# A change to a kernel

A Trainium2 kernel in Tile for eight cores. Each change is traced through the code before it is run; then its result is given, and at the end why.

## The inputs

From the reference program:

~~~python
kernel_name = 'mk_adj_resnorm_d4_adj_r2_50ebd6'
~~~

The reference program's inputs, by name, type and shape, before any split over the cores:

~~~text
x: bfloat16 [2048, 256]
adj: bfloat16 [2048, 2048]
L0_gnn_t: bfloat16 [1]
L0_gnn_weight: bfloat16 [256, 256]
L2_gnn_Wq: bfloat16 [256, 2048]
L2_gnn_Wk: bfloat16 [256, 2048]
L2_gnn_Wv: bfloat16 [256, 2048]
L2_gnn_Wout: bfloat16 [2048, 256]
L3_gnn_weight: bfloat16 [256, 256]
L3_gnn_bias: bfloat16 [256]
~~~

## The kernel

This version passes the check below.

~~~python
import numpy as np
import ml_dtypes
import concourse.bass as bass
import concourse.tile as tile
from concourse import mybir
BF = mybir.dt.bfloat16
F32 = mybir.dt.float32
ALU = mybir.AluOpType
ACTF = mybir.ActivationFunctionType
GROUPS = [list(range(8))]
EPS = 1e-5
ORD = [(rh, 2 * c2 + cc_) for c2 in range(4) for rh in range(2) for cc_ in range(2)]
ESHIFT = 40.0
INV_LO, INV_HI = 1e-30, 2e-9
def input_shard_spec():
    return {"L2_gnn_Wout": (("core_a", "core_b", "hbm"), None)}
def kernel(tc, ins, outs):
    nc = tc.nc
    out = outs[0]
    sel_np = np.zeros((128, 2, 4, 128), np.float32)
    for p in range(128):
        for b in range(2):
            for j in range(4):
                sel_np[p, b, j, 64 * b + 4 * (p % 16) + j] = 1.0
    sel_np = sel_np.reshape(128, 1024).astype(ml_dtypes.bfloat16)
    sel_d = nc.inline_tensor(sel_np, name="sel_c")
    def dep(later, earlier):
        tc.add_manual_dep(later.ins, earlier.ins.name,
                          mybir.DependencyInfo(mybir.DependencyClass.Sync, mybir.DependencyReason.DATA),
                          reason="dma order")
    with tc.sbuf_pool(name="sb", bufs=1) as sb, tc.sbuf_pool(name="wk", bufs=3) as wk, \
            tc.psum_pool(name="ps", bufs=1) as ps:
        def T(shape, name, dt=BF, tag=None):
            return sb.tile(shape, dt, name=name, tag=tag or name)
        def bank(tag, dt=F32, bufs=1):
            return ps.tile([128, 512] if dt == F32 else [128, 1024], dt, name=f"bank_{tag}", tag=tag, bufs=bufs)
        pid = nc.sync.partition_id()
        ident = T([128, 128], "ident")
        adjR = [T([128, 2048], f"adjR{t}", tag="r3" + "ab"[t]) for t in range(2)]
        xs = T([128, 2, 8, 256], "xs", tag="r0")
        xo = T([128, 2, 256], "xo")
        W0 = T([128, 2, 256], "W0")
        W3 = T([128, 2, 256], "W3")
        tt = T([128, 1], "tt")
        Wq = T([128, 2, 2048], "Wq")
        Wk = T([128, 2, 2048], "Wk")
        Wv = T([128, 2, 2048], "Wv", tag="r4")
        Wo = T([128, 2, 256], "Wo")
        sel = T([128, 2, 4, 128], "sel")
        biasb = T([128, 256], "biasb")
        adj = ins["adj"]
        x = ins["x"]
        xv = x[:, :].rearrange("(p h c) d -> p h c d", h=2, c=8)
        nc.scalar.dma_start(out=xs[:, 0, 0:4], in_=xv[:, 0, 0:4])
        nc.scalar.dma_start(out=xs[:, 0, 4:6], in_=xv[:, 0, 4:6])
        aown = adj[bass.ds(pid * 256, 256), :].rearrange("(p t) m -> t p m", t=2)
        xown = x[bass.ds(pid * 256, 256), :].rearrange("(p t) m -> p t m", t=2)
        for nt in range(2):
            nc.sync.dma_start(out=adjR[nt][:], in_=aown[nt])
        nc.sync.dma_start(out=xs[:, 0, 6:8], in_=xv[:, 0, 6:8])
        nc.sync.dma_start(out=xs[:, 1], in_=xv[:, 1])
        nc.sync.dma_start(out=tt[:], in_=ins["L0_gnn_t"][None, :].to_broadcast([128, 1]))
        nc.sync.dma_start(out=xo[:], in_=xown)
        nc.sync.dma_start(out=W0[:], in_=ins["L0_gnn_weight"][:, :].rearrange("(k p) e -> p k e", p=128))
        wvv = ins["L2_gnn_Wv"][:, :].rearrange("(k p) e -> p k e", p=128)
        nc.sync.dma_start(out=Wv[:, :, 0:1024], in_=wvv[:, :, 0:1024])
        nc.sync.dma_start(out=Wv[:, :, 1024:2048], in_=wvv[:, :, 1024:2048])
        nc.sync.dma_start(out=Wo[:], in_=ins["L2_gnn_Wout"][:, :].rearrange("(k p) e -> p k e", p=128))
        wkv = ins["L2_gnn_Wk"][:, :].rearrange("(k p) e -> p k e", p=128)
        nc.sync.dma_start(out=Wk[:, :, 0:512], in_=wkv[:, :, 0:512])
        wqv = ins["L2_gnn_Wq"][:, :].rearrange("(k p) (v t e) -> t p k v e", p=128, v=4, t=2)
        Wqv = Wq[:].rearrange("p k (v t e) -> p t k v e", v=4, t=2)
        def load_wq(t):
            return [nc.sync.dma_start(out=Wqv[:, t, k], in_=wqv[t][:, k]) for k in range(2)]
        late1 = load_wq(0)
        late1.append(nc.sync.dma_start(out=W3[:], in_=ins["L3_gnn_weight"][:, :].rearrange("(k p) e -> p k e", p=128)))
        late1.append(nc.sync.dma_start(out=Wk[:, :, 512:2048], in_=wkv[:, :, 512:2048]))
        x1s = T([128, 2, 258], "x1s")
        x1g = [T([128, 8, 258], f"x1g{t}", tag=f"rx{t}") for t in range(2)]
        ETo = T([128, 4, 16, 64], "ETo", tag="r5")
        ETg = [T([128, 8, 16, 64], f"ETg{q}") for q in range(4)]
        recvP = T([128, 8, 256], "recvP")
        recvA = T([128, 4, 256], "recvA")
        recvB = T([128, 4, 256], "recvB")
        x3s = T([128, 2, 256], "x3s")
        x3g = [T([128, w, 256], f"x3g{t}") for t, w in enumerate((8, 4, 4))]
        hs = T([128, 2, 256], "hs")
        cen = T([128, 2, 256], "cen")
        W3c = T([128, 2, 256], "W3c")
        epsb = T([128, 1], "epsb", F32)
        ys = T([128, 2, 256], "ys")
        yg = [T([128, 8, 256], f"yg{t}") for t in range(2)]
        wz = T([128, 512], "wz", tag="partB")
        nc.vector.memset(wz[:], 0.0)
        pw = bank("M")
        for _ in range(10):
            nc.tensor.matmul(pw[:], lhsT=wz[:, 0:128], rhs=wz[:], start=True, stop=True)
        mhalf = T([128, 2], "mhalf", F32)
        phalf = T([128, 2], "phalf", F32)
        esh = T([128, 1], "esh", F32)
        ones = T([128, 1], "ones")
        onesf = T([128, 1], "onesf", F32)
        ones2 = T([128, 128], "ones2")
        nc.gpsimd.memset(ones2[:], 1.0)
        nc.gpsimd.affine_select(out=ident[:], in_=ones2[:], pattern=[[1, 128]], compare_op=ALU.is_equal, fill=0.0,
                                base=0, channel_multiplier=-1)
        nc.gpsimd.memset(epsb[:], EPS)
        junk = T([128, 1], "junk", F32)
        nc.scalar.preload_act_table_set("natural_log_exp_and_others")
        nc.gpsimd.memset(mhalf[:], -0.5)
        nc.gpsimd.memset(phalf[:], 0.5)
        nc.gpsimd.memset(esh[:], ESHIFT)
        nc.gpsimd.memset(ones[:], 1.0)
        nc.gpsimd.memset(onesf[:], 1.0)
        nc.gpsimd.memset(x1s[:, :, 256:257], 1.0)
        nc.gpsimd.memset(x1s[:, :, 257:258], 0.0)
        nc.gpsimd.memset(cen[:], -1.0 / 256.0)
        for k in range(2):
            blk = cen[:, k, k * 128:k * 128 + 128]
            nc.gpsimd.tensor_tensor(blk, blk, ident[:], ALU.add)
        ttf = T([128, 1], "ttf", F32)
        omt = T([128, 1], "omt", F32)
        def vec_copy(o, i):
            nc.vector.tensor_copy(o, i)
        def act_copy(o, i):
            nc.scalar.copy(o, i)
        def stats_a(v, lo=0, hi=128):
            st = wk.tile([128, 6], F32, name="ln_st")
            mv = wk.tile([128, 2], F32, name="ln_mv")
            rstd = wk.tile([128, 1], F32, name="ln_rstd")
            nc.vector.bn_stats(st[lo:hi], v)
            nc.vector.bn_aggr(mv[lo:hi], st[lo:hi])
            nc.vector.tensor_scalar(rstd[lo:hi], mv[lo:hi, 1:2], EPS, None, ALU.add)
            def fin():
                nc.gpsimd.tensor_tensor(rstd[lo:hi], rstd[lo:hi], mhalf[lo:hi, 0:1], ALU.pow)
                return mv[lo:hi, 0:1], rstd[lo:hi]
            return fin
        def rsq(rstd, var):
            nc.scalar.activation(rstd, var, ACTF.Ln, bias=epsb[:])
            nc.scalar.activation(rstd, rstd, ACTF.Exp, scale=-0.5)
        def stats_l(v):
            st = wk.tile([128, 6], F32, name="ln_st")
            mv = wk.tile([128, 2], F32, name="ln_mv")
            rstd = wk.tile([128, 1], F32, name="ln_rstd")
            nc.vector.bn_stats(st[:], v)
            nc.vector.bn_aggr(mv[:], st[:])
            rsq(rstd[:], mv[:, 1:2])
            return mv[:, 0:1], rstd[:]
        def stats_s(v, lo=0, hi=128, eps=None):
            st = wk.tile([128, 6], F32, name="ln_st")
            mv = wk.tile([128, 2], F32, name="ln_mv")
            rstd = wk.tile([128, 1], F32, name="ln_rstd")
            nc.vector.bn_stats(st[lo:hi], v)
            nc.vector.bn_aggr(mv[lo:hi], st[lo:hi])
            nc.scalar.activation(rstd[lo:hi], mv[lo:hi, 1:2], ACTF.Abs_reciprocal_sqrt, bias=epsb[lo:hi] if eps is None else eps)
            return mv[lo:hi, 0:1], rstd[lo:hi]
        def norm(o, v, m, r):
            return nc.vector.tensor_scalar(o, v, m, r, ALU.subtract, ALU.mult)
        shared = [g[:] for g in x1g] + [e[:] for e in ETg] + [recvP[:], recvA[:], recvB[:]] + [g[:] for g in x3g] + [g[:] for g in yg]
        with tc.collective(replica_groups=GROUPS, shared_outs=shared, sems=17) as cc:
            sem = list(cc.sems)
            def gather(dst, src, pat, **kw):
                s = sem.pop(0)
                r = cc.remote_dma_broadcast_einops(dst, src, remote_sem=s, repeat=pat, **kw)
                cc.wait_inc(s, 16, acquire=[dst])
                return cc.last_trigger
            def exchange(dst, src):
                s = sem.pop(0)
                cc.remote_dma_broadcast_einops(dst, src, remote_sem=s, rearrange="R (S i) j d -> S (R i) j d")
                cc.wait_inc(s, 16, acquire=[dst])
            def exchange_rows(dst, srcs):
                s = sem.pop(0)
                for q, src in enumerate(srcs):
                    cc.remote_dma_broadcast_einops(dst[64 * q:64 * q + 64], src, remote_sem=s, rearrange="R (S i) j d -> S (i j) R d")
                cc.wait_inc(s, 16 * len(srcs), acquire=[dst])
            ET = mybir.EngineType
            with tc.manual_schedule(engines={ET.PE, ET.DVE, ET.Activation, ET.Pool}):
                adjT = T([128, 16, 256], "adjT", tag="rA")
                adjTv = adjT[:].rearrange("p (a r b) n -> p r a b n", a=4, r=2)
                adjTi = adjT[:].rearrange("p (g e k t) n -> p t e g k n", g=2, e=2, k=2)
                cnt = T([128, 2], "cnt", F32)
                rcnt = T([128, 2], "rcnt", F32)
                inc = T([128, 2, 2048], "inc", tag="r2")
                sd = T([128, 2, 128], "sd", tag="x3T")
                sB = T([128, 256], "sB", tag="ys")
                xoT = T([128, 2, 256], "xoT")
                W0s = T([128, 2, 2, 256], "W0s", tag="Wvo")
                zT = T([128, 2, 256], "zT")
                pz = [bank(f"O{i}") for i in range(4)]
                def adj_tr(nt, rh, ev, lo=0, hi=4):
                    pt = bank("M", BF) if (nt, rh) == (0, 1) else bank("A", BF, 3)
                    for c in range(2 * lo, 2 * hi):
                        nc.tensor.transpose(pt[:, c * 128:c * 128 + 128], adjR[nt][:, 8 * rh + c::16], ident[:])
                    return lambda: ev(adjTv[:, rh, lo:hi, :, nt * 128:nt * 128 + 128],
                                      pt[:, 256 * lo:256 * hi].rearrange("p (a b n) -> p a b n", a=hi - lo, b=2))
                def count(nt):
                    nc.vector.tensor_scalar(inc[:, nt, :], adjR[nt][:, :], 0.0, 0.0, ALU.is_gt, ALU.add,
                                            accum_out=cnt[:, nt:nt + 1])
                    nc.vector.tensor_scalar(rcnt[:, nt:nt + 1], cnt[:, nt:nt + 1], 1e-24, None, ALU.max)
                    nc.gpsimd.tensor_tensor(rcnt[:, nt:nt + 1], rcnt[:, nt:nt + 1], mhalf[:, 0:1], ALU.pow)
                def scale_d(nt):
                    nc.vector.tensor_scalar(sd[:, nt, :], ident[:], rcnt[:, nt:nt + 1], None, ALU.mult)
                def scale_b():
                    pb = bank("A", F32, 3)[:, 0:256]
                    nc.tensor.matmul(pb, lhsT=ones2[:], rhs=sd[:].rearrange("p t n -> p (t n)"), start=True, stop=True)
                    act_copy(sB[:], pb)
                def inc_mask(t):
                    nc.vector.tensor_scalar(incT[t][:].rearrange("p (g e k) n -> p (g e k) n", g=2, e=2),
                                            adjT[:, t::2, :], 0.0, None, ALU.is_gt)
                def inc_half(t, e):
                    return incT[t][:].rearrange("p (g e k) n -> p e g k n", g=2, e=2)[:, e]
                def inc_mul(eng, t, e, g):
                    o = inc_half(t, e)[:, g]
                    eng.tensor_tensor(o, o, sB[:, None, :].to_broadcast([128, 2, 256]), ALU.mult)
                def inc_add(eng, t, e, g):
                    o = inc_half(t, e)[:, g]
                    eng.tensor_tensor(o, o, adjTi[:, t, e, g], ALU.add)
                def l0(nt, rh, c0=0, c1=8):
                    for c in range(c0, c1):
                        for dt in range(2):
                            nc.tensor.matmul(pz[2 * nt + dt][:, 0:128], lhsT=xs[:, rh, c, dt * 128:dt * 128 + 128],
                                             rhs=adjT[:, ORD.index((rh, c)), nt * 128:nt * 128 + 128],
                                             start=(rh == 0 and c == 0), stop=(rh == 1 and c == 7))
                def z_out(nt):
                    sl = slice(nt * 128, nt * 128 + 128)
                    vec_copy(zT[:, 0, sl], pz[2 * nt][:, 0:128])
                    act_copy(zT[:, 1, sl], pz[2 * nt + 1][:, 0:128])
                def y_mm(nt, tag):
                    py = bank(tag)
                    nc.tensor.matmul(py[:, 0:256], lhsT=ident[:], rhs=xo[:, nt, :], start=True, stop=False)
                    for k, a in enumerate((xoT, zT)):
                        for dt in range(2):
                            nc.tensor.matmul(py[:, 0:256], lhsT=a[:, dt, nt * 128:nt * 128 + 128], rhs=W0s[:, k, dt, :],
                                             start=False, stop=(k + dt == 2))
                    return py
                def exp_adj(q, lo=0, hi=16):
                    nc.scalar.activation(ETo[:, q, lo:hi], adjT[:, lo:hi, 64 * q:64 * q + 64], ACTF.Exp, scale=2.0, bias=esh[:])
                def mask_adj(q):
                    eq = wk.tile([128, 16, 64], BF, name="eq", bufs=1)
                    nc.vector.tensor_scalar(eq[:], adjT[:, :, 64 * q:64 * q + 64], 0.0, None, ALU.not_equal)
                    nc.vector.tensor_tensor(ETo[:, q], ETo[:, q], eq[:], ALU.mult)
                gat = []
                def send_e(q):
                    for lo, hi in ([(0, 4), (4, 16)] if q == 0 else [(0, 16)]):
                        gat.append(gather(ETg[q][:, :, lo:hi, :], ETo[:, q, lo:hi, :], "R p k i -> S p R k i"))
                WvT = None
                def wvt(c2, ev):
                    pt = bank("A", BF, 3) if c2 < 3 else bank("M", BF)
                    for cc_ in range(2):
                        c = 2 * c2 + cc_
                        for dpt in range(2):
                            for dt in range(2):
                                o = cc_ * 512 + dpt * 256 + dt * 128
                                nc.tensor.transpose(pt[:, o:o + 128],
                                                    Wv[:, dt, c * 256 + dpt * 128:c * 256 + dpt * 128 + 128], ident[:])
                    ev(WvT[:, 2 * c2:2 * c2 + 2], pt[:].rearrange("p (c a b) -> p c a b", c=2, a=2))
                def wvo_at(dt, c2):
                    if c2 < 2:
                        return Wvo[:, dt, c2]
                    return Wv[:, dt, 512 * c2:512 * c2 + 512].rearrange("p (c e) -> p c e", c=2)
                def wvo(c2, dt, pw, ev):
                    for cc_ in range(2):
                        c = 2 * c2 + cc_
                        for dpt in range(2):
                            nc.tensor.matmul(pw[:, cc_ * 256:cc_ * 256 + 256], lhsT=WvT[:, c, dpt, dt * 128:dt * 128 + 128],
                                             rhs=Wo[:, dpt, :], start=(dpt == 0), stop=(dpt == 1))
                    ev(wvo_at(dt, c2), pw[:].rearrange("p (c e) -> p c e", c=2))
                def send_x1(t):
                    for e in range(2):
                        gather(x1g[t][:, 4 * e:4 * e + 4, :], x1s[e::2, t, :], "R (i k) d -> S (R i) k d", sizes={"k": 4})
                e0 = [adj_tr(0, 0, act_copy, 2 * h, 2 * h + 2) for h in range(2)]
                e1 = adj_tr(0, 1, vec_copy)
                e0[0]()
                e0[1]()
                count(0)
                e1()
                l0(0, 0, 0, 4)
                e2 = [adj_tr(1, 0, act_copy, 2 * h, 2 * h + 2) for h in range(2)]
                e2[0]()
                e2[1]()
                e3 = adj_tr(1, 1, vec_copy)
                count(1)
                scale_d(0)
                e3()
                l0(0, 0, 4, 8)
                l0(1, 0)
                incT = [T([128, 8, 256], f"incT{h}", tag="r3" + "ab"[h]) for h in range(2)]
                scale_d(1)
                inc_mask(0)
                nc.gpsimd.tensor_copy(ttf[:], tt[:])
                nc.gpsimd.tensor_scalar(omt[:], ttf[:], -1.0, 1.0, ALU.mult, ALU.add)
                l0(0, 1, 0, 2)
                scale_b()
                inc_mul(nc.vector, 0, 0, 0)
                inc_add(nc.gpsimd, 0, 0, 0)
                nc.vector.tensor_scalar(W0s[:, 1], W0[:], ttf[:], None, ALU.mult)
                nc.vector.tensor_scalar(W0s[:, 0], W0[:], omt[:], None, ALU.mult)
                inc_mul(nc.vector, 0, 0, 1)
                inc_add(nc.gpsimd, 0, 0, 1)
                l0(0, 1, 2, 4)
                pt = bank("A", BF, 3)
                for dt in range(2):
                    for nt in range(2):
                        nc.tensor.transpose(pt[:, dt * 256 + nt * 128: dt * 256 + nt * 128 + 128],
                                            xo[:, nt, dt * 128:dt * 128 + 128], ident[:])
                l0(0, 1, 4, 8)
                act_copy(xoT[:], pt[:, 0:512].rearrange("p (a b) -> p a b", a=2))
                z_out(0)
                exp_adj(0)
                inc_mul(nc.vector, 0, 1, 0)
                l0(1, 1, 0, 3)
                y0 = y_mm(0, "M")
                l0(1, 1, 3, 8)
                m0, r0 = stats_l(y0[:, 0:256])
                inc_mul(nc.vector, 0, 1, 1)
                z_out(1)
                inc_add(nc.gpsimd, 0, 1, 0)
                ln0 = norm(x1s[:, 0, 0:256], y0[:, 0:256], m0, r0)
                send_x1(0)
                WvT = T([128, 8, 2, 256], "WvT", tag="r0")
                wvt(0, act_copy)
                y1 = y_mm(1, "O0")
                inc_add(nc.vector, 0, 1, 1)
                m1, r1 = stats_l(y1[:, 0:256])
                inc_mask(1)
                wvt(1, act_copy)
                ln1 = norm(x1s[:, 1, 0:256], y1[:, 0:256], m1, r1)
                send_x1(1)
                for d in late1:
                    dep(d, ln1)
                wvt(2, act_copy)
                wvt(3, act_copy)
                Wvo = T([128, 2, 2, 2, 256], "Wvo")
                inc_mul(nc.vector, 1, 0, 0)
                inc_add(nc.gpsimd, 1, 0, 0)
                inc_mul(nc.vector, 1, 0, 1)
                inc_add(nc.vector, 1, 0, 1)
                inc_mul(nc.vector, 1, 1, 0)
                inc_mul(nc.vector, 1, 1, 1)
                inc_add(nc.vector, 1, 1, 0)
                inc_add(nc.vector, 1, 1, 1)
                for q in range(1, 3):
                    exp_adj(q)
                mask_adj(0)
                send_e(0)
                x2o = T([128, 2, 256], "x2o")
                x2T = T([128, 2, 256], "x2T")
                rdeg = T([128, 2], "rdeg", F32)
                p1 = [bank(f"O{1 + nt}") for nt in range(2)]
                for t in range(2):
                    for e in range(2):
                        for nt in range(2):
                            for k in (0, 2, 1, 3):
                                nc.tensor.matmul(p1[nt][:, 0:257], lhsT=inc_half(t, e)[:, k % 2, k // 2, nt * 128:nt * 128 + 128],
                                                 rhs=x1g[t][:, 4 * e + k, 0:257], start=(t + e + k == 0), stop=(t + e + k == 5))
                evs = []
                for c2, dt, tag in ((0, 0, "O3"), (0, 1, "M"), (1, 0, "O0"), (1, 1, "A"), (2, 0, "O3")):
                    if len(evs) == 4:
                        evs[0]()
                    wvo(c2, dt, bank(tag, F32, 3 if tag == "A" else 1), lambda o, i: evs.append(lambda: act_copy(o, i)))
                lns = []
                for nt in range(2):
                    v = wk.tile([128, 256], F32, name="v")
                    lns.append((v, p1[nt], *[wk.tile([128, w], F32, name=nm) for w, nm in ((6, "ln_st"), (2, "ln_mv"), (1, "ln_rstd"))]))
                def l1_ops(nt):
                    v, p, st, mv, rstd = lns[nt]
                    nc.vector.reciprocal(rdeg[:, nt:nt + 1], p[:, 256:257])
                    yield
                    nc.vector.scalar_tensor_tensor(v[:], p[:, 0:256], rdeg[:, nt:nt + 1], x1s[:, nt, 0:256], ALU.mult, ALU.add)
                    yield
                    nc.vector.bn_stats(st[:], v[:])
                    yield
                    nc.vector.bn_aggr(mv[:], st[:])
                    yield
                    rsq(rstd[:], mv[:, 1:2])
                    yield
                    norm(x2o[:, nt, :], v[:], mv[:, 0:1], rstd[:])
                    yield
                ga, gb = l1_ops(0), l1_ops(1)
                for g in (ga, ga, ga, gb, ga, gb, ga):
                    next(g)
                evs[1]()
                for g in (gb, gb, gb, ga, gb):
                    next(g)
                evs[2]()
                evs[3]()
                evs[4]()
                x2p = []
                def x2_tr(nt):
                    pt = bank("A", BF, 3)
                    for dt in range(2):
                        nc.tensor.transpose(pt[:, dt * 128:dt * 128 + 128], x2o[:, nt, dt * 128:dt * 128 + 128], ident[:])
                    vec_copy(x2T[:, :, nt * 128:nt * 128 + 128], pt[:, 0:256].rearrange("p (a b) -> p a b", a=2))
                x2_tr(0)
                w21 = []
                wvo(2, 1, bank("M"), lambda o, i: w21.append((o, i)))
                x2_tr(1)
                act_copy(*w21[0])
                wvo(3, 0, bank("O0"), act_copy)
                adjC = None
                def center_w_mm():
                    pw = bank("O0")
                    for dt in range(2):
                        for k in range(2):
                            nc.tensor.matmul(pw[:, dt * 256:dt * 256 + 256], lhsT=cen[:, k, dt * 128:dt * 128 + 128],
                                             rhs=W3[:, k, :], start=(k == 0), stop=(k == 1))
                    return lambda: act_copy(W3c[:], pw[:].rearrange("p (a b) -> p a b", a=2))
                KT = [T([128, 8, 256], f"KT{t}", tag="r3" + "ab"[t]) for t in range(2)]
                QT = T([128, 2, 2048], "QT", tag="r2")
                Vp = [T([128, 8, 257], f"Vp{rh}", tag=f"rx{rh}") for rh in range(2)]
                for rh in range(2):
                    nc.gpsimd.memset(Vp[rh][:, :, 256:257], 1.0)
                def proj_t(W, dst, c2, dpt, ev):
                    pk = bank("A", F32, 3)
                    for cc_ in range(2):
                        c = 2 * c2 + cc_
                        for dt in range(2):
                            nc.tensor.matmul(pk[:, cc_ * 256:cc_ * 256 + 256],
                                             lhsT=W[:, dt, c * 256 + dpt * 128:c * 256 + dpt * 128 + 128],
                                             rhs=x2T[:, dt, :], start=(dt == 0), stop=(dt == 1))
                    ev(dst[dpt][:, 2 * c2:2 * c2 + 2, :], pk[:].rearrange("p (c r) -> p c r", c=2))
                def proj_q(q, dpt, ev):
                    pk = bank("A", F32, 3)
                    for v in range(4):
                        c = 2 * v + q // 2
                        for dt in range(2):
                            nc.tensor.matmul(pk[:, v * 128:v * 128 + 128],
                                             lhsT=Wq[:, dt, c * 256 + dpt * 128:c * 256 + dpt * 128 + 128],
                                             rhs=x2T[:, dt, :].rearrange("p (t r h u) -> p h t r u", t=2, r=8, h=2)[:, q % 2],
                                             start=(dt == 0), stop=(dt == 1))
                    ev(QT[:, dpt, q * 512:q * 512 + 512].rearrange("p (x t v) -> p v t x", t=2, v=4),
                       pk[:].rearrange("p (v t x) -> p v t x", v=4, t=2))
                def proj_v(c2, rh, ev):
                    pk = bank("A", F32, 3)
                    for dt in range(2):
                        nc.tensor.matmul(pk[:], lhsT=x2T[:, dt, rh * 128:rh * 128 + 128], rhs=wvo_at(dt, c2), start=(dt == 0), stop=(dt == 1))
                    ev(Vp[rh][:, 2 * c2:2 * c2 + 2, 0:256], pk[:].rearrange("p (c e) -> p c e", c=2))
                partA = None
                partB = T([128, 4, 256], "partB")
                x3o = T([128, 256], "x3o", F32)
                xb = T([128, 2, 256], "xb")
                x3T = T([128, 2, 128], "x3T")
                rd0 = T([128, 1], "rd0", F32)
                vT = [T([128, 2, 64], f"vT{q}") for q in (2, 3)]
                dis = T([128, 2], "dis", F32)
                deg = T([128, 2], "deg", F32)
                sdeg = T([128, 2], "sdeg", F32)
                epsd = T([128, 2], "epsd", F32)
                bs = T([128, 2, 256], "bs")
                def rows(q):
                    return q // 2, 64 * (q % 2), 64 * (q % 2) + 64
                def add_heads(pm, q):
                    rv = recvB if q == 3 else recvA
                    nc.tensor.matmul(pm[:, 0:256], lhsT=ident[:], rhs=x2o[:, 1, :], start=True, stop=False)
                    for j in range(4):
                        nc.tensor.matmul(pm[:, 0:256], lhsT=sel[:, q % 2, j, :], rhs=rv[:, j, :], start=False, stop=(j == 3))
                def add_heads_t(q, pts, ev):
                    b = q - 2
                    rv = recvB if b else recvA
                    rc = slice(64 * b, 64 * b + 64)
                    for dt in range(2):
                        dc = slice(dt * 128, dt * 128 + 128)
                        nc.tensor.matmul(pts[dt], lhsT=x2o[:, 1, dc], rhs=ident[:, rc], start=True, stop=False)
                        for j in range(4):
                            nc.tensor.matmul(pts[dt], lhsT=rv[:, j, dc], rhs=sel[:, b, j, rc], start=False, stop=(j == 3))
                    for dt in range(2):
                        ev(vT[b][:, dt, :], pts[dt])
                def residual(lo, hi, nt, v, m, r):
                    rs = wk.tile([128, 1], F32, name="rs")
                    nc.vector.tensor_tensor(rs[lo:hi], r, sdeg[lo:hi, nt:nt + 1], ALU.mult)
                    norm(x3o[lo:hi, :], v, m, rs[lo:hi])
                    nc.gpsimd.tensor_tensor(xb[lo:hi, nt, :], x3o[lo:hi, :], bs[lo:hi, nt, :], ALU.add)
                def x3_tr(nt, tag, hi=128):
                    pt = bank(tag, BF, 3 if tag == "A" else 1)
                    for dt in range(2):
                        nc.tensor.transpose(pt[:, dt * hi:dt * hi + hi], x3s[0:hi, nt, dt * 128:dt * 128 + 128], ident[0:hi, 0:hi])
                    act_copy(x3T[:, :, 0:hi], pt[:, 0:2 * hi].rearrange("p (a b) -> p a b", a=2))
                def times_w(aT, W, tag, lo=0, hi=128):
                    ph = bank(tag, F32, 3 if tag == "A" else 1)
                    for dt in range(2):
                        nc.tensor.matmul(ph[lo:hi, 0:256], lhsT=aT[:, dt, :], rhs=W[:, dt, :], start=(dt == 0), stop=(dt == 1))
                    return ph
                def send_h(piece):
                    if piece == 0:
                        gather(x3g[0][:], hs[:, 0, :], "R p d -> S p R d")
                    else:
                        gather(x3g[piece][:], hs[64 * piece - 64:64 * piece, 1, :], "R (k i) d -> S (R i) k d", sizes={"k": 4})
                def tail01():
                    add = nc.vector.tensor_tensor
                    add(hsum[:, 0:2], recvP[:, 0:2], recvP[:, 2:4], ALU.add)
                    yield
                    add(hsum[:, 2:4], recvP[:, 4:6], recvP[:, 6:8], ALU.add)
                    yield
                    add(hsum[:, 0:2], hsum[:, 0:2], hsum[:, 2:4], ALU.add)
                    add(hsum[:, 0], hsum[:, 0], x2o[:, 0, :], ALU.add)
                    yield
                    v = hsum[:, 0]
                    add(v, v, hsum[:, 1], ALU.add)
                    m, r = stats_a(v)()
                    yield
                    nc.vector.tensor_tensor(rd0[:], r, dis[:, 0:1], ALU.mult)
                    norm(x3s[:, 0, :], v, m, rd0[:])
                    yield
                    x3_tr(0, "A")
                    yield
                    act_copy(hs[:, 0, :], times_w(x3T, W3, "A")[:, 0:256])
                    send_h(0)
                    residual(0, 128, 0, v, m, r)
                def score(q, n, between=None):
                    rh, c = ORD[n]
                    S = bank("A", F32, 3)
                    for dpt in range(2):
                        nc.tensor.matmul(S[:], lhsT=KT[dpt][:, c, rh * 128:rh * 128 + 128],
                                         rhs=QT[:, dpt, q * 512:q * 512 + 512], start=(dpt == 0), stop=(dpt == 1))
                    ex = wk.tile([128, 512], BF, name="ex")
                    P = wk.tile([128, 512], BF, name="P", bufs=8)
                    nc.scalar.activation(ex[:], S[:], ACTF.Exp, scale=1.0 / 16.0)
                    if between:
                        between()
                    nc.vector.tensor_tensor(P[:].rearrange("p (r i) -> p r i", r=8), ex[:].rearrange("p (r i) -> p r i", r=8),
                                            ETg[q][:, :, n, :], ALU.mult)
                    return P
                fbS = fbA = fbT = PT = hsum = None
                rsum = T([128, 4, 4], "rsum", F32)
                I32 = mybir.dt.int32
                flag = T([128, 2], "flag", F32)
                bad = T([128, 24], "bad")
                def range_check(qs):
                    w = 4 * len(qs)
                    r = rsum[:, qs[0]:qs[-1] + 1, :].rearrange("p q j -> p (q j)")
                    nc.vector.scalar_tensor_tensor(bad[:, 0:w], r, INV_LO, r, ALU.max, ALU.not_equal)
                    nc.vector.scalar_tensor_tensor(bad[:, w:2 * w], r, INV_HI, r, ALU.min, ALU.not_equal)
                def count_bad(w, pf):
                    nc.tensor.matmul(pf, lhsT=ones[:], rhs=bad[:, 0:w], start=True, stop=True)
                def unsafe(k):
                    return nc.values_load(flag[0:1, k:k + 1].bitcast(I32), min_val=0, max_val=0x7fffffff)
                Ob = {}
                def pv1(q, n, P, j):
                    rh, c = ORD[n]
                    nc.tensor.matmul(Ob[q][j][:, 0:257], lhsT=P[:, j::4], rhs=Vp[rh][:, c, :], start=(n == 0), stop=(n == 15))
                def pv(q, n, P):
                    if n == 0:
                        Ob[q] = [bank(f"O{j}") for j in range(4)]
                    for j in range(4):
                        pv1(q, n, P, j)
                    if n == 15:
                        for j in range(4):
                            nc.vector.reciprocal(rsum[:, q, j:j + 1], Ob[q][j][:, 256:257])
                        if q == 2:
                            range_check([0, 1, 2])
                        for j in range(4):
                            normalise(q, j)
                def normalise(q, j, dve=None):
                    o = partB[:, j, :] if q == 3 else partA[:, q, j, :]
                    rs = rsum[:, q, j:j + 1]
                    if j % 2 if dve is None else dve:
                        nc.vector.tensor_scalar(o, Ob[q][j][:, 0:256], rs, None, ALU.mult)
                    else:
                        nc.scalar.activation(o, Ob[q][j][:, 0:256], ACTF.Copy, scale=rs)
                def softmax_with_max(q, row, j, late):
                    for r in range(8):
                        nc.sync.dma_start(out=fbA[16 * r:16 * r + 16, 0, :], in_=adj[bass.ds(row + 2 * j + 256 * r, 16, step=8), :])
                    qx = wk.tile([128, 2, 128], BF, name="qx", bufs=1)
                    tag = "O1" if late else "M"
                    nc.vector.tensor_copy(qx[:], QT[:, :, bass.ds(q * 512 + j, 128, step=4)])
                    aV = fbA[:, 0, :].rearrange("p (w h c) -> p c h w", h=2, c=8)
                    mv = fbA[:, 1, :].rearrange("p (c h w) -> p c h w", c=8, h=2)
                    sv = fbS[:].rearrange("p (c h w) -> p c h w", c=8, h=2)
                    for b in range(4):
                        S = bank(tag)
                        for dpt in range(2):
                            nc.tensor.matmul(S[:], lhsT=qx[:, dpt, :], rhs=KT[dpt][:, 2 * b:2 * b + 2, :],
                                             start=(dpt == 0), stop=(dpt == 1))
                        nc.scalar.activation(fbS[:, b * 512:b * 512 + 512], S[:], ACTF.Copy, scale=1.0 / 16.0)
                    for h in range(2):
                        nc.vector.scalar_tensor_tensor(sv[:, :, h], aV[:, :, h], 2.0, sv[:, :, h], ALU.mult, ALU.add)
                        nc.vector.tensor_scalar(mv[:, :, h], aV[:, :, h], 0.0, None, ALU.not_equal)
                    nc.vector.tensor_tensor(fbS[:], fbS[:], fbA[:, 1, :], ALU.mult)
                    nc.vector.tensor_scalar(fbT[:], fbA[:, 1, :], -1.0, 1e6, ALU.add, ALU.mult)
                    nc.vector.tensor_tensor(fbS[:], fbS[:], fbT[:], ALU.add)
                    mx = wk.tile([128, 1], F32, name="mx")
                    sm = wk.tile([128, 1], F32, name="sm")
                    nc.vector.tensor_reduce(mx[:], fbS[:], mybir.AxisListType.X, ALU.max)
                    nc.vector.tensor_scalar(mx[:], mx[:], -1.0, None, ALU.mult)
                    nc.scalar.activation(fbT[:], fbS[:], ACTF.Exp, bias=mx[:], accum_out=sm[:])
                    nc.vector.tensor_tensor(fbA[:, 1, :], fbT[:], fbA[:, 1, :], ALU.mult)
                    nc.vector.reciprocal(sm[:], sm[:])
                    for h in range(2):
                        pt = bank(tag, BF)
                        for k in range(8):
                            o = h * 1024 + k * 128
                            nc.tensor.transpose(pt[:, k * 128:k * 128 + 128], fbA[:, 1, o:o + 128], ident[:])
                        vec_copy(PT[:, 8 * h:8 * h + 8, :], pt[:].rearrange("p (k n) -> p k n", k=8))
                    O = bank(tag)
                    for k in range(16):
                        nc.tensor.matmul(O[:, 0:256], lhsT=PT[:, k, :], rhs=Vp[k % 2][:, k // 2, 0:256], start=(k == 0), stop=(k == 15))
                    o = partB[:, bass.ds(j, 1), :] if late else partA[:].rearrange("p q j d -> p (q j) d")[:, bass.ds(q * 4 + j, 1), :]
                    nc.vector.tensor_scalar(o, O[:, 0:256].rearrange("p (a d) -> p a d", a=1), sm[:], None, ALU.mult)
                def add_x3(jt):
                    nc.tensor.matmul(py[jt][:, 0:256], lhsT=ident[:], rhs=xb[:, jt, :], start=False, stop=(jt == 1))
                def agg(jt, piece, lo=0, hi=8):
                    s0, w = ((0, 8), (8, 4), (12, 4))[piece]
                    for k in range(lo, min(w, hi)):
                        nc.tensor.matmul(py[jt][:, 0:256], lhsT=adjC[:, s0 + k, jt::2], rhs=x3g[piece][:, k, :],
                                         start=(piece == 0 and k == 0), stop=(jt == 0 and piece == 2 and k == w - 1))
                for dpt in range(2):
                    proj_t(Wk, KT, 0, dpt, act_copy if dpt else vec_copy)
                for dpt in range(2):
                    proj_q(0, dpt, act_copy if dpt else vec_copy)
                for rh in range(2):
                    proj_v(0, rh, act_copy if rh else vec_copy)
                bg = []
                def step():
                    while bg:
                        try:
                            next(bg[0])
                            return
                        except StopIteration:
                            bg.pop(0)
                pend = []
                def check_a():
                    pd = bank("M")
                    for jt in range(2):
                        for h in range(2):
                            nc.tensor.matmul(pd[:, jt:jt + 1], lhsT=csb[:, h, jt::2], rhs=ones[:], start=(h == 0), stop=(h == 1))
                    count_bad(24, pd[0:1, 4:28])
                    nc.vector.tensor_reduce(flag[0:1, 0:1], pd[0:1, 4:28], mybir.AxisListType.X, ALU.max)
                    vec_copy(deg[:], pd[:, 0:2])
                    nc.gpsimd.tensor_tensor(dis[:], deg[:], mhalf[:], ALU.pow)
                    nc.gpsimd.tensor_tensor(sdeg[:], deg[:], phalf[:], ALU.pow)
                    nc.gpsimd.tensor_scalar(epsd[:], deg[:], EPS, None, ALU.mult)
                    for nt in range(2):
                        nc.gpsimd.tensor_scalar(bs[:, nt, :], biasb[:], sdeg[:, nt:nt + 1], None, ALU.mult)
                def branch_a():
                    nonlocal fbS, fbA, fbT, PT, hsum
                    fbS = T([128, 2048], "fbS", F32, tag="Wq")
                    fbA = T([128, 2, 2048], "fbA", tag="Wk")
                    fbT = T([128, 2048], "fbT", F32, tag="r0")
                    PT = T([128, 16, 128], "PT", tag="r5")
                    with tc.If(unsafe(0) != 0):
                        with tc.For_i(0, 2, 1) as fq:
                            with tc.For_i(0, 4, 1) as fj:
                                softmax_with_max(fq, fq * 128, fj, False)
                        with tc.For_i(0, 4, 1) as fj:
                            softmax_with_max(2, 1, fj, False)
                    exchange_rows(recvP[:], [partA[:, q] for q in range(2)])
                    exchange(recvA[:], partA[:, 2])
                    hsum = T([128, 4, 256], "hsum", F32, tag="ETg0")
                for q in range(4):
                    for n in range(16):
                        if q == 0 and n in (4, 6):
                            exp_adj(3, 4 * n - 16, 4 * n - 8)
                        if q == 0 and n in (4, 8, 10):
                            mask_adj(n // 4 + n // 10)
                            send_e(n // 4 + n // 10)
                        if q == 0 and n in (2, 5, 9):
                            for dpt in range(2):
                                proj_t(Wk, KT, {2: 1, 5: 2, 9: 3}[n], dpt, act_copy if dpt else vec_copy)
                        if q == 0 and n == 7:
                            wvo(3, 1, bank("M"), act_copy)
                        if q == 0 and n in (3, 6, 11):
                            for rh in range(2):
                                proj_v({3: 1, 6: 2, 11: 3}[n], rh, act_copy if rh else vec_copy)
                        if q == 0 and n == 10:
                            adjC = T([128, 16, 256], "adjC", tag="rA")
                            late = []
                            acol = adj[:, bass.ds(pid * 256, 256)]
                            late.append(nc.sync.dma_start(out=adjC[:, 0:8, :], in_=acol.rearrange("(r p t) j -> t p r j", t=2, p=128)[0]))
                            ahi = acol.rearrange("(r s i t) j -> r t i s j", r=8, t=2, s=8)
                            for r in range(8):
                                late.append(nc.sync.dma_start(out=adjC[16 * r:16 * r + 16, 8:16, :], in_=ahi[r, 1]))
                            late.append(nc.sync.dma_start(out=sel[:], in_=sel_d[:, :].rearrange("p (b j m) -> p b j m", b=2, j=4)))
                            late.append(nc.sync.dma_start(out=biasb[:], in_=ins["L3_gnn_bias"][None, :].to_broadcast([128, 256])))
                            late += load_wq(1)
                            for d in late:
                                dep(d, gat[-1])
                        if q == 0 and n == 15:
                            partA = T([128, 3, 4, 256], "partA", tag="r4")
                        if q < 3 and n in (12, 14):
                            proj_q(q + 1, (n - 12) // 2, vec_copy)
                        if q == 1 and n == 4:
                            csum = T([128, 256], "csum", F32)
                            nc.gpsimd.tensor_tensor(csum[:], adjC[:, 0, :], adjC[:, 1, :], ALU.add)
                            for kt in range(2, 16):
                                nc.gpsimd.tensor_tensor(csum[:], csum[:], adjC[:, kt, :], ALU.add)
                            csb = T([128, 2, 256], "csb", tag="xoT")
                            nc.gpsimd.tensor_copy(csb[:, 0, :], csum[:])
                            nc.gpsimd.tensor_tensor(csb[:, 1, :], csum[:], csb[:, 0, :], ALU.subtract)
                        pend.append((q, n, score(q, n, {(3, 3): check_a, (3, 5): branch_a}.get((q, n)))))
                        if q == 3 and n >= 14:
                            if n == 14:
                                step()
                            continue
                        if q and n in (2, 3):
                            pass
                        elif len(pend) > 2:
                            pv(*pend.pop(0))
                        if q and n in (5, 6):
                            pv(*pend.pop(0))
                        if q == 3 and n == 7:
                            bg.append(tail01())
                        if n < 12:
                            step()
                while len(pend) > 1:
                    pv(*pend.pop(0))
                    step()
                for j in range(4):
                    pv1(*pend[0], j)
                    nc.vector.reciprocal(rsum[:, 3, j:j + 1], Ob[3][j][:, 256:257])
                normalise(3, 0)
                normalise(3, 2)
                normalise(3, 3, False)
                while bg:
                    step()
                pm2 = bank("M")
                add_heads(pm2, 2)
                range_check([3])
                py = [bank("A", F32, 3), bank("A", F32, 3)]
                pf = bank("A", F32, 3)
                count_bad(8, pf[0:1, 0:8])
                add_heads_t(2, [pm2[:, 256:320], pm2[:, 320:384]], act_copy)
                w3c_out = center_w_mm()
                agg(0, 0, 0, 4)
                normalise(3, 1)
                w3c_out()
                nc.vector.tensor_reduce(flag[0:1, 1:2], pf[0:1, 0:8], mybir.AxisListType.X, ALU.max)
                with tc.If(unsafe(1) != 0):
                    with tc.For_i(0, 4, 1) as fj:
                        softmax_with_max(3, 129, fj, True)
                exchange(recvB[:], partB[:])
                nc.scalar.activation(junk[:], epsb[:], ACTF.Abs_reciprocal_sqrt)
                v2 = pm2[0:64, 0:256]
                m2, r2 = stats_a(v2, 0, 64)()
                h2 = times_w(vT[0], W3c, "A", 0, 64)
                nc.vector.tensor_scalar(hs[0:64, 1, :], h2[0:64, 0:256], r2, dis[0:64, 1:2], ALU.mult, ALU.mult)
                agg(0, 0, 4, 6)
                pm3 = bank("O2")
                add_heads(pm3, 3)
                v3 = pm3[64:128, 0:256]
                add_heads_t(3, [bank("O3")[:, 0:64], bank("O1")[:, 0:64]], act_copy)
                agg(0, 0, 6, 8)
                h3 = times_w(vT[1], W3c, "O0", 64, 128)
                send_h(1)
                m3, r3 = stats_s(v3, 64, 128)
                nc.vector.tensor_scalar(hs[64:128, 1, :], h3[64:128, 0:256], r3, dis[64:128, 1:2], ALU.mult, ALU.mult)
                send_h(2)
                residual(0, 64, 1, v2, m2, r2)
                residual(64, 128, 1, v3, m3, r3)
                agg(1, 0)
                add_x3(0)
                for piece in (1, 2):
                    for jt in range(2):
                        agg(jt, piece)
                add_x3(1)
                ov = out[:, :].rearrange("(r p t) d -> p r t d", t=2, p=128)
                fst = [[wk.tile([128, w], F32, name=nm) for w, nm in ((6, "ln_st"), (2, "ln_mv"), (1, "ln_rstd"))] for _ in range(2)]
                def stats(jt):
                    nc.vector.bn_stats(fst[jt][0][:], py[jt][:, 0:256])
                def aggr(jt):
                    nc.vector.bn_aggr(fst[jt][1][:], fst[jt][0][:])
                    nc.scalar.activation(fst[jt][2][:], fst[jt][1][:, 1:2], ACTF.Abs_reciprocal_sqrt, bias=epsd[:, jt:jt + 1])
                def finish(jt):
                    norm(ys[:, jt, :], py[jt][:, 0:256], fst[jt][1][:, 0:1], fst[jt][2][:])
                    gather(yg[jt][:], ys[:, jt, :], "R p d -> S p R d")
                    nc.sync.dma_start(out=ov[:, :, jt, :], in_=yg[jt][:])
                stats(0)
                aggr(0)
                stats(1)
                finish(0)
                aggr(1)
                finish(1)
~~~

## The check

Each version is built for the chip and then run in the instruction-level simulator with its race detector on. The run must end, and the outputs must be finite and agree with the reference within bounds. A version can fail by a data race, a semaphore race, a deadlock, NaN or inf, wrong values, a read of memory that it has not written, or a refusal by the build. The simulator fills memory that was never written with NaN and refuses most reads of bytes that still belong to an earlier tile. Tile gives a tile its slot at its first write; tiles of one tag take their slots in the order in which the code first writes them, while other ready work may be reordered; a deadlock over slots is found when the kernel is built. The race detector takes semaphore waits and drains, with what follows from them, as order. Queue order serves between TensorE's matmuls and transposes, except in the row-tile case below; on another engine it does not order a compute instruction's write after an earlier compute instruction's read, whatever the distance. It also counts as data races, when nothing orders them, two engines on one PSUM bank and 32-partition quadrant, reads included; two matmuls from different row tiles of one tiling mode into one bank and quadrant; and two Pool instructions in which different Q7 cores both read or both write the same 16 partitions, the cores being counted from each operand's start partition. A wait on an engine's compute instruction covers its earlier compute instructions. Most reads of SBUF or PSUM bytes last written under another tensor's name are refused, padding included.

## Change 1, to the kernel above

~~~diff
--- before.py
+++ after.py
@@ -55,8 +55,9 @@
         nc.scalar.dma_start(out=xs[:, 0, 4:6], in_=xv[:, 0, 4:6])
         aown = adj[bass.ds(pid * 256, 256), :].rearrange("(p t) m -> t p m", t=2)
         xown = x[bass.ds(pid * 256, 256), :].rearrange("(p t) m -> p t m", t=2)
-        for nt in range(2):
-            nc.sync.dma_start(out=adjR[nt][:], in_=aown[nt])
+        for h in range(2):
+            nc.sync.dma_start(out=adjR[0][64 * h:64 * h + 64], in_=aown[0][64 * h:64 * h + 64])
+        nc.sync.dma_start(out=adjR[1][:], in_=aown[1])
         nc.sync.dma_start(out=xs[:, 0, 6:8], in_=xv[:, 0, 6:8])
         nc.sync.dma_start(out=xs[:, 1], in_=xv[:, 1])
         nc.sync.dma_start(out=tt[:], in_=ins["L0_gnn_t"][None, :].to_broadcast([128, 1]))
@@ -189,8 +190,14 @@
                 pz = [bank(f"O{i}") for i in range(4)]
                 def adj_tr(nt, rh, ev, lo=0, hi=4):
                     pt = bank("M", BF) if (nt, rh) == (0, 1) else bank("A", BF, 3)
-                    for c in range(2 * lo, 2 * hi):
-                        nc.tensor.transpose(pt[:, c * 128:c * 128 + 128], adjR[nt][:, 8 * rh + c::16], ident[:])
+                    def half(p0, p1):
+                        for c in range(2 * lo, 2 * hi):
+                            nc.tensor.transpose(pt[:, c * 128 + p0:c * 128 + p1], adjR[nt][p0:p1, 8 * rh + c::16], ident[p0:p1, p0:p1])
+                    if nt == 0:
+                        halves.append(half)
+                        half(0, 64)
+                    else:
+                        half(0, 128)
                     return lambda: ev(adjTv[:, rh, lo:hi, :, nt * 128:nt * 128 + 128],
                                       pt[:, 256 * lo:256 * hi].rearrange("p (a b n) -> p a b n", a=hi - lo, b=2))
                 def count(nt):
@@ -268,8 +275,11 @@
                 def send_x1(t):
                     for e in range(2):
                         gather(x1g[t][:, 4 * e:4 * e + 4, :], x1s[e::2, t, :], "R (i k) d -> S (R i) k d", sizes={"k": 4})
+                halves = []
                 e0 = [adj_tr(0, 0, act_copy, 2 * h, 2 * h + 2) for h in range(2)]
                 e1 = adj_tr(0, 1, vec_copy)
+                for half in halves:
+                    half(64, 128)
                 e0[0]()
                 e0[1]()
                 count(0)
@@ -283,7 +293,7 @@
                 scale_d(0)
                 e3()
                 l0(0, 0, 4, 8)
-                l0(1, 0)
+                l0(1, 0, 0, 4)
                 incT = [T([128, 8, 256], f"incT{h}", tag="r3" + "ab"[h]) for h in range(2)]
                 scale_d(1)
                 inc_mask(0)
@@ -295,8 +305,6 @@
                 inc_add(nc.gpsimd, 0, 0, 0)
                 nc.vector.tensor_scalar(W0s[:, 1], W0[:], ttf[:], None, ALU.mult)
                 nc.vector.tensor_scalar(W0s[:, 0], W0[:], omt[:], None, ALU.mult)
-                inc_mul(nc.vector, 0, 0, 1)
-                inc_add(nc.gpsimd, 0, 0, 1)
                 l0(0, 1, 2, 4)
                 pt = bank("A", BF, 3)
                 for dt in range(2):
@@ -306,11 +314,13 @@
                 l0(0, 1, 4, 8)
                 act_copy(xoT[:], pt[:, 0:512].rearrange("p (a b) -> p a b", a=2))
                 z_out(0)
+                inc_mul(nc.vector, 0, 0, 1)
+                inc_add(nc.gpsimd, 0, 0, 1)
                 exp_adj(0)
                 inc_mul(nc.vector, 0, 1, 0)
-                l0(1, 1, 0, 3)
+                l0(1, 0, 4, 8)
                 y0 = y_mm(0, "M")
-                l0(1, 1, 3, 8)
+                l0(1, 1)
                 m0, r0 = stats_l(y0[:, 0:256])
                 inc_mul(nc.vector, 0, 1, 1)
                 z_out(1)
~~~

### Trace

1. The hunks in order.
   - Load of `adjR[0]`: one DMA becomes two, over partitions 0-63 and 64-127; `adjR[1]` is still loaded whole.
   - `adj_tr`: each transpose for `nt == 0` is cut into `half(0, 64)` at once and `half(64, 128)` later. Touched: bank `M`, two slots of tag `A`, `adjR[0]`, `ident`.
   - `halves = []` and the loop running `half(64, 128)` before `e0[0]()`.
   - `l0(1, 0)` becomes `l0(1, 0, 0, 4)`. Banks O2, O3.
   - `inc_mul`/`inc_add` for (0, 0, 1) leave their old place.
   - They return after `z_out(0)`; `l0(1, 0, 4, 8)` goes before `y0`, and `l0(1, 1)` after it is whole.

2. The two loads. `adjR[0][64 * h:64 * h + 64]` with h = 0, 1 covers rows 0-63 and 64-127, from the same rows of `aown[0]`. Every partition is written once under the name `adjR0`. `count(0)` reads all 128 partitions in program order after both, so Tile makes it wait for both DMAs. Nothing is left unwritten.

3. Names. Inside `adj_tr`, `half` is local; the later `for half in halves` binds a name in the kernel function. `halves` is assigned before the first `adj_tr` call. Each closure keeps its own `pt`, `lo`, `hi`, `nt`, `rh`. Three entries result: (0,0) with lo, hi = 0, 2; (0,0) with 2, 4; and (0,1) with 0, 4. Python raises nothing here.

4. Indices of the split transpose. First trip for e0[0]: c = 0, p0 = 0, p1 = 64: output `pt[:, 0:64]`, input `adjR[0][0:64, 0::16]`, which is 64 partitions by 128 columns, identity 64 by 64. The result is 128 partitions by 64 columns, as declared. Its partner c = 0, (64, 128) writes `pt[:, 64:128]` from partitions 64-127 with `ident[64:128, 64:128]`. Middle, e0[1], c = 4: `pt[:, 512:576]` then `pt[:, 576:640]`. Last, e1, c = 7: `pt[:, 896:960]` then `pt[:, 960:1024]`. The pieces tile the columns that the evictions read.

5. Do bf16 transpose writes of 64 columns land properly? The Trainium skill's PSUM page says a 2-byte transpose writes pairs as one 4-byte word and is right for unit step, even runs and 4-byte-aligned starts. Starts are multiples of 64 elements, i.e. 128 bytes, and the run is 64. Values are placed correctly, and since transposes overwrite, cleared `has_written` bits cost nothing.

6. Which part of the array does each half use? The input's start partition gives the row position: `half(0, 64)` contracts over partitions 0-63, row tile at 0; `half(64, 128)` over partitions 64-127, row tile at 64. Both have 64 rows and an output over all 128 partitions, hence the same tiling mode with two different row tiles. Both write the same `pt`, that is the same 2 KiB bank in all four quadrants. The distinct columns do not separate them, because the rule is per bank and quadrant.

7. Is there an order between the two beyond the PE queue? For e0[0] the PE sequence is 4 transposes of row tile 0 into its bank, 4 into e0[1]'s bank, 8 into bank M, then 4 of row tile 64 into e0[0]'s bank, 4 into e0[1]'s, 8 into M. The first of the second group waits for the second `adjR[0]` DMA. That semaphore is raised by the DMA, which neither reads nor follows any PE instruction, so it says nothing about the first group having finished. The evictions, which do wait on PE, are issued after both groups: `e0[0]()` follows the loop. No PE instruction in between waits on an engine that waited on the first group. There is no drain. The slots for e0[0] and e0[1] are the first two of three in tag `A`, and bank M was previously used only by PE's warm-up matmuls, so no slot wait brings back such an order either.

8. Does Tile add a wait on PE itself? Tile gives two TensorE instructions in one bank only queue order, and names writes from different row tiles into one bank as the case it does not make safe. The Trainium skill's PSUM page states that different row tiles cannot access one bank at the same time, that software must synchronise them, and that two such writes into one bank and quadrant raise the collision error. The check says the same: queue order serves TensorE except across row tiles. The pair is therefore unordered, in three banks, on every schedule.

9. `l0(1, ...)` regrouped. Order for nt = 1 is now (rh 0, c 0-3), (rh 0, c 4-7), (rh 1, c 0-7). `start` occurs at rh 0, c 0 and `stop` at rh 1, c 7, in banks O2 and O3, which nothing else uses in between. `y_mm(0, "M")` between them writes bank M, whose earlier tile e1 was evicted long before. `xs` is last read by `l0(1, 1)`, still ahead of the first write of `WvT`, which takes tag `r0`. These reads are closed by program order.

10. Moved `inc_mul(nc.vector, 0, 0, 1)` reads `sB`, written by `scale_b()`, and the masked half from `inc_mask(0)`; both precede it. Its add on Pool reads `adjT`, complete since `e3()`. The consumer, the `p1` loop, comes much later. Vector now first does `z_out(0)`, which waits on `l0(0, 1)`; that in turn waits on nothing from the moved operations, so no cycle forms.

11. Weighing. Layout, values, slots and the reordering all hold up. The fault is the pair from steps 6 to 8: row tiles 0 and 64 writing one PSUM bank and quadrant with only queue order between, at the very start of the kernel. It does not depend on timing elsewhere. The forecast is that the race detector reports a data race there first.

Verdict before the run: it fails with a data race (chance of passing: 10 in 100).

### Result

The version failed with a data race.

~~~text
concourse.bass_interp.WorkerRaceCondition: Worker process crashed during simulation: 1 (exit code 1), 2 (exit code 1), 3 (exit code 1), 4 (exit code 1), 5 (exit code 1), 6 (exit code 1), 7 (exit code 1), 8 (exit code 1)
Worker 1 raised bass_rust.PsumBankConflict: PSUM bank conflict (core 0): PE WRITE(bank_A_213) and the earlier PE WRITE(bank_A_213) both use PSUM bank 5, partitions 0-31, and nothing orders them: the earlier instruction is PE instruction #28 and engine PE is only synchronized with PE instructions through #20. PSUM collision: two Tensor Engine matmuls from different row tiles (stationary operands at SBUF partitions 0 and 64, tiling mode 64x128) write the same PSUM bank quadrant (partitions 0-127 and 0-127) without ordering. The PE array runs different row tiles of one tiling mode concurrently; o [cut]
Prior Instruction I-217 :  PE Matmult out=[dt.bfloat16@bank_A_213_set+384:[[1024, 128], [1, 64]]] in=[dt.bfloat16@ident_105_set:[[128, 64], [1, 64]], dt.bfloat16@adjR0_106_set+3:[[2048, 64], [16, 128]]] start_tensor_calc=True stop_tensor_calc=True is_transpose=True tile_size=(64, 128) tile_position=(0, 0) ldweights=False  layer=timed_kernel
Current Instruction I-232 :  PE Matmult out=[dt.bfloat16@bank_A_213_set+64:[[1024, 128], [1, 64]]] in=[dt.bfloat16@ident_105_set+8256:[[128, 64], [1, 64]], dt.bfloat16@adjR0_106_set+131072:[[2048, 64], [16, 128]]] start_tensor_calc=True stop_tensor_calc=True is_transpose=True tile_size=(64, 128) tile_position=(64, 0) ldweights=False  layer=timed_kernel
Prior Instruction Traceback:
File "kernel.py", line 279, in kernel
e0 = [adj_tr(0, 0, act_copy, 2 * h, 2 * h + 2) for h in range(2)]
File "kernel.py", line 198, in adj_tr
half(0, 64)
File "kernel.py", line 195, in half
nc.tensor.transpose(pt[:, c * 128
~~~

## Trying a fix

Steps 6 to 8 found it. The message pairs I-217, `tile_position=(0, 0)`, with I-232, `tile_position=(64, 0)`, in `bank_A_213`, PSUM bank 5, synchronized only through #20. Each bank needs its row-tile-0 writes finished before row tile 64 writes; a half eviction between them supplies that. Bank `M` needs it too.

~~~diff
--- before.py
+++ after.py
@@ -194,11 +194,10 @@
                         for c in range(2 * lo, 2 * hi):
                             nc.tensor.transpose(pt[:, c * 128 + p0:c * 128 + p1], adjR[nt][p0:p1, 8 * rh + c::16], ident[p0:p1, p0:p1])
+                        return lambda: ev(adjTv[:, rh, lo:hi, :, nt * 128 + p0:nt * 128 + p1],
+                                          pt[:, 256 * lo:256 * hi].rearrange("p (a b n) -> p a b n", a=hi - lo, b=2)[:, :, :, p0:p1])
                     if nt == 0:
-                        halves.append(half)
-                        half(0, 64)
-                    else:
-                        half(0, 128)
-                    return lambda: ev(adjTv[:, rh, lo:hi, :, nt * 128:nt * 128 + 128],
-                                      pt[:, 256 * lo:256 * hi].rearrange("p (a b n) -> p a b n", a=hi - lo, b=2))
+                        half(0, 64)()
+                        return half
+                    return half(0, 128)
                 def count(nt):
                     nc.vector.tensor_scalar(inc[:, nt, :], adjR[nt][:, :], 0.0, 0.0, ALU.is_gt, ALU.add,
@@ -276,9 +275,8 @@
                     for e in range(2):
                         gather(x1g[t][:, 4 * e:4 * e + 4, :], x1s[e::2, t, :], "R (i k) d -> S (R i) k d", sizes={"k": 4})
-                halves = []
                 e0 = [adj_tr(0, 0, act_copy, 2 * h, 2 * h + 2) for h in range(2)]
                 e1 = adj_tr(0, 1, vec_copy)
-                for half in halves:
-                    half(64, 128)
+                e0 = [half(64, 128) for half in e0]
+                e1 = e1(64, 128)
                 e0[0]()
                 e0[1]()
~~~

Each first-half eviction waits for its row-tile-0 transposes, and the row-tile-64 transposes of that `pt` should wait for the eviction, since Tile serialises two engines in one bank of a tile. Both evictions together fill the same `adjT` columns, and each reads only written columns. The new risk is that the tracker keeps no edge for disjoint columns, or that a sliced pattern is refused; both look small. The regrouped `l0` calls held up in step 9. Chance of passing: 86 in 100.

The patched version passed the check.

The run confirms that an eviction between the two row tiles orders them, in the `A` banks and in `M`; it was not run on a chip. The patch cures the fault and keeps the split load. The second-half transposes into each bank now wait for the eviction of its first half, and there are three more evictions. Moving the second halves to the `O` banks, idle until `l0`, is another place to mend; no run tested that.

## Why change 1 failed

The deciding rule is printed in the check (queue order does not serve across row tiles) and on the Trainium skill's PSUM page. Before the change each transpose spanned all 128 partitions, one row tile, for which queue order suffices. A chip's results are at risk where the two overlap: that page reports error 1004 or silently wrong sums for such matmul pairs; this transpose pair was not run there.

The trace in hindsight. Steps 6 to 8 decided it, and they hold. The result does not settle steps 9 and 10 by itself; the patched version keeps the regrouped `l0` and the moved `inc_mul`, and it passed, which settles them for the simulator. Step 8's "in three banks" is shown for one of them; the run stopped there, and the patched version orders all three.

To carry over. When a TensorE transpose or matmul is split along its input partitions, check whether the pieces become different row tiles of one tiling mode writing one PSUM bank and quadrant; disjoint columns and queue order do not separate them.
